# A change to a kernel

A Trainium2 kernel in raw Bass. Each change is traced through the code before it is run; then its result is given, and at the end why.

## The inputs

From the reference program:

~~~python
kernel_name = 'mk_gps_d1_gnn_r32_85af66'
~~~

The reference program's inputs, by name, type and shape:

~~~text
x: float32 [3125, 256]
src: int32 [50000]
dst: int32 [50000]
L0_gnn_W1: float32 [256, 128]
L0_gnn_b1: float32 [128]
L0_gnn_W2: float32 [128, 256]
L0_gnn_b2: float32 [256]
L0_mix_t: float32 [4]
L0_mix_w_qkv: float32 [256, 384]
L0_mix_mem_kv: float32 [2, 4, 32, 4]
L0_mix_w_out: float32 [128, 256]
L0_mix_b_out: float32 [256]
L0_mix_g_out: float32 [256]
L0_mix_g_pre: float32 [256]
L0_ffn_router_w: float32 [8, 256]
L0_ffn_w1: float32 [8, 256, 256]
L0_ffn_b1: float32 [8, 256]
L0_ffn_w2: float32 [8, 256, 256]
L0_ffn_b2: float32 [8, 256]
~~~

## The kernel

This version passes the check below. Parts that the changes do not touch are left out, as marked.

~~~python
from contextlib import ExitStack
import concourse.bass as bass
from concourse import mybir
ALU = mybir.AluOpType
ACT = mybir.ActivationFunctionType
AX = mybir.AxisListType
F32 = mybir.dt.float32
BF16 = mybir.dt.bfloat16
F16 = mybir.dt.float16
F32R = mybir.dt.float32r
I32 = mybir.dt.int32
P = 128
NODES, DIM, HID, EDGES = 3125, 256, 128, 50000
HEADS, HEAD_DIM, MEM = 4, 32, 4
EXPERTS = 8
W = 5
PT = 125
C = 5
SLOTS = C * W
# ... lines 20 to 23 left out
STEPS = 1024
CH = STEPS // P
KEYS = SLOTS * W
NO_NODE = 4000
NO_KEY = 1000.0
UNIT = 8
# ... lines 30 to 36 left out
BLOCK_ORDER = [*range(C - 1, -1, -1)]
AHEAD = 3
SUM_GROUPS = ((0, 1), (2, 3), (4,))
SG = len(SUM_GROUPS)
QKV = 3 * HID
ROW = DIM + 2 * EXPERTS
# ... lines 43 to 55 stand in the diff
        self.eng, self.sem, self.n, self.base = eng, sem, 0, 0
    def did(self, ins):
        ins.then_inc(self.sem, 1)
        self.n += 1
    def wait(self):
        self.eng.wait_ge(self.sem, self.base + self.n)
# ... lines 62 to 66 left out
def gps_layer(nc, x, src, dst, gnn_w1, gnn_b1, gnn_w2, gnn_b2, w_qkv, mem_kv, w_out, b_out, g_out,
              g_pre, router_w, moe_w1, moe_b1, moe_w2, moe_b2, out):
    ctx = ExitStack()
    with ctx:
        def sb(name, shape, dt, scope=ctx):
            return scope.enter_context(nc.sbuf_tensor(name, shape, dt))
        def sem(name):
            return ctx.enter_context(nc.semaphore(name))
        psA, psB, psC, psD = (ctx.enter_context(nc.psum_tensor(f"ps{n}", [P, 1024], F32)) for n in "ABCD")
        ident = sb("ident", [P, P], F32)
        ident_row = sb("ident_row", [P, P], F32)
        diag = sb("diag", [P, P], F16)
        second_scale = sb("second_scale", [P, SLOTS], F32)
        ident_col = sb("ident_col", [P, 1], F32)
        iota_j = sb("iota_j", [P, P, PAIR], BF16)
        acc = sb("acc", [P, SLOTS, DIM], F32)
# ... lines 83 to 89 left out
        scale = sb("scale", [P, 2, 2], F32)
        b1_all = sb("b1_all", [P, HID], F32)
        w2g = sb("w2g", [P, DIM], F32)
        stats = sb("stats", [P, SLOTS, 6], F32)
        mv = sb("mv", [P, SLOTS, 2], F32)
        rstd = sb("rstd", [P, SLOTS], F32)
# ... lines 96 to 99 left out
        wr = sb("wr", [P, 2, EXPERTS], F32)
# ... lines 101 to 107 left out
        COUNTS_BYTES = KEYS * P * 2
        HOT_BYTES = 2 * UNIT * 2 * P * 2
# ... lines 110 to 186 left out
        with ExitStack() as st:
            part2 = sb("part2", [P, 2, CH, W * HID], F16, st)
            post = sb("post", [P, W * HID], F32, st)
            aggT = sb("aggT", [P, W, P], F32, st)
# ... lines 191 to 197 left out
        expert_out = nc.dram_tensor("expert_out", [2 * NODES, DIM], F32).ap()
        kept = nc.dram_tensor("kept_counts", [SPILLED, P, P * KEYS], F16).ap()
        HS_SEL_BYTES = SLOTS * HID * 4 + CH * WINDOWS * 2 + 16
        with ExitStack() as st:
            w1_now = sb("w1_now", [P, 2, 2, 2, DIM], F32R, st)
            xs = sb("xs", [P, X_BUFS, 2, ROW], F32, st)
            sb("before_xT_hi", [P, HS_SEL_BYTES - 2 * 4 * DIM * 4 - X_BUFS * 2 * ROW * 4], mybir.dt.uint8, st)
            xT_hi = sb("xT_hi", [P, 2, 2, SLOT], F32R, st)
# ... lines 206 to 228 stand in the diff
            members = sb("members", [P, EXPERTS], F32, st)
            passed = sb("passed", [P, EXPERTS], BF16, st)
            region_at = sb("region_at", [P, EXPERTS], F32, st)
            logit = sb("logit", [P, W, EXPERTS], F32, st)
# ... lines 233 to 239 stand in the diff
            place_of = sb("place_of", [P, W, EXPERTS], F32, st)
            place_f = sb("place_f", [P, 2, W], F32, st)
            place = sb("place", [P, 2, SLOTS], I32, st)
            upto = sb("upto", [1, EXPERTS, EXPERTS], F32, st)
# ... lines 244 to 261 stand in the diff
        in_x = sem("in_x")
        in_w = sem("in_w")
        in_w1, in_w2 = sem("in_w1"), sem("in_w2")
# ... lines 265 to 302 left out
        attended_ok = sem("attended_ok")
# ... lines 304 to 310 stand in the diff
        summed = sem("summed")
        sums_out = sem("sums_out")
        sums_added = sem("sums_added")
# ... lines 314 to 319 stand in the diff
        w_hi_ok = sem("w_hi_ok")
        w_lo_ok = sem("w_lo_ok")
# ... lines 322 to 324 left out
        router_in = sem("router_in")
# ... lines 326 to 340 stand in the diff
        slots_high_ok = sem("slots_high_ok")
        slots_low_ok = sem("slots_low_ok")
        in_b2 = sem("in_b2")
        b2_added = sem("b2_added")
        w1_now_ok = sem("w1_now_ok")
        gate_row_ok = sem("gate_row_ok")
        gate_ok = sem("gate_ok")
# ... lines 348 to 354 stand in the diff
        first_back_ok = sem("first_back_ok")
        merged = sem("merged")
# ... lines 357 to 367 left out
        second_ok = sem("second_ok")
        stored = sem("stored")
        kept_ok = [sem(f"kept_ok{k}") for k in range(SPILLED)]
# ... lines 371 to 379 stand in the diff
        def sum_bank(g, d):
            return (psB[:, 0:512], psB[:, 512:1024], psC[:, 0:512])[g][:, 2 * HID * (d % 2):2 * HID * (d % 2) + 2 * HID]
# ... lines 382 to 388 left out
        def _(sp):
# ... lines 390 to 431 left out
            for k in range(SPILLED):
                sp.wait_ge(counts_ok, UNITS * (k + 1))
                sp.dma_start(kept[k], counts[:, k % BUFFERS].rearrange("p s j -> p (s j)")).then_inc(kept_ok[k], 16)
            for i in range(BUFFERS, CH):
                k = FIRST_ORDER.index(SECOND_ORDER[i])
                sp.wait_ge(kept_ok[k], 16)
                sp.wait_ge(summed, SG * (CH + i - BUFFERS + 1))
                sp.dma_start(counts[:, i % BUFFERS].rearrange("p s j -> p (s j)"),
# ... lines 440 to 460 stand in the diff
                for lo, hi in ((0, 112), (112, PT)):
                    sp.dma_start(back[lo:hi, c], back_v[lo:hi, c]).then_inc(back_in[c], 16)
            for c in range(C):
                sp.wait_ge(out_ready, c + 1)
# ... lines 465 to 470 left out
        def _(pool):
# ... lines 472 to 480 left out
            pool.iota(ident_row[:, :], [[1, P]], base=0, channel_multiplier=0, **kw).then_inc(consts, 1)
# ... lines 482 to 485 left out
# ... lines 486 to 506 stand in the diff
        @block.vector
        def _(v):
# ... lines 509 to 784 left out
# ... lines 785 to 791 stand in the diff
                st.wait()
                for d in range(W):
                    st.did(v.max_index(topi[0:PT, d, :], top[0:PT, d, :], logit[0:PT, d, :]))
                v.tensor_tensor(gap[0:PT], top[0:PT, :, 1], top[0:PT, :, 0], ALU.subtract).then_inc(logit_ok, 1)
                st.wait()
                for j in range(2):
                    st.did(v.tensor_tensor(pick[0:PT, j], ident_row[0:PT, 0:EXPERTS].unsqueeze(1).to_broadcast([PT, W, EXPERTS]),
# ... lines 799 to 810 stand in the diff
                                       row_of[0:PT, W * c:W * c + W].unsqueeze(2).to_broadcast([PT, W, EXPERTS]), ALU.mult, ALU.add).then_inc(weights_in_row, 1)
                st.wait()
# ... lines 813 to 819 stand in the diff
                v.tensor_tensor(passed[0:PT], passed[0:PT], members[0:PT], ALU.add).then_inc(members_ok, 1)
                st.did(v.tensor_tensor(picked[0:PT], pick[0:PT], place_of[0:PT].unsqueeze(1).to_broadcast([PT, 2, W, EXPERTS]), ALU.mult))
                st.wait()
                st.did(v.tensor_reduce(place_f[0:PT], picked[0:PT], AX.X, ALU.add))
                st.wait()
                v.tensor_copy(place[0:PT, :, W * c:W * c + W], place_f[0:PT]).then_inc(place_ok, 1)
            def second_layer(c):
# ... lines 827 to 835 stand in the diff
                    st.did(v.bn_stats(stats[0:PT, d, :], a[:, d, :]))
                st.wait()
                for d in range(W):
# ... lines 839 to 852 stand in the diff
                v.tensor_tensor(a, a, rows[0:PT, c, :, 0:DIM], ALU.add).then_inc(acc_tok_ok, 1)
# ... lines 854 to 870 left out
            st.did(v.tensor_tensor(upto[:], ident_row[0:1, 0:EXPERTS].unsqueeze(1).to_broadcast([1, EXPERTS, EXPERTS]),
                                   ident_row[0:1, 0:EXPERTS].unsqueeze(2).to_broadcast([1, EXPERTS, EXPERTS]), ALU.is_le))
# ... lines 873 to 940 stand in the diff
                    v.wait_ge(slots_high_ok, n + 1)
                    if n >= 2:
# ... lines 943 to 973 stand in the diff
# ... lines 974 to 978 left out
        def _(pe):
# ... lines 980 to 1145 left out
            def second_sums(i, lo, hi):
                if i >= BUFFERS and lo == 0:
                    pe.wait_ge(back_ok[FIRST_ORDER.index(SECOND_ORDER[i])], 16)
                for n in range(lo, hi):
                    add_sum(i % BUFFERS, SUM_LIST if i else BY_BLOCK, n, CH + i)
            def merge_transposed(c):
# ... lines 1152 to 1164 left out
                m.then_inc(merged, 1)
            def times_w2(c):
                pe.wait_ge(second_sums_ok, 2 * c + 2)
                if c:
# ... lines 1169 to 1183 stand in the diff
            def logits(c):
                pe.wait_ge(token_full_ok, 3 * c + 3)
                if c:
# ... lines 1187 to 1205 stand in the diff
            second_sums(5, 0, Q)
            merge_transposed(0)
# ... lines 1208 to 1214 stand in the diff
            second_sums(6, Q, 2 * Q)
            ranks(0)
            times_w2(1)
# ... lines 1218 to 1252 stand in the diff
                if t + 2 < MOE_TILES:
                    n = t + 2
                    pe.wait_ge(slots_in[n % X_BUFS], 16 * (n // X_BUFS + 1))
                    if n >= 2:
                        pe.wait_ge(slots_low_ok, n - 1)
                    for q in range(2):
                        for k in range(2):
# ... lines 1260 to 1265 stand in the diff
                    pe.wait_ge(slots_low_ok, n + 1)
                    for h in range(2):
                        at = 512 * h
# ... lines 1269 to 1273 left out
                                              (xT_hi, xT_lo)[b][:, n % 2, k, :], start=(i == 0 and k == 0), stop=(i == 2 and k == 1))
# ... lines 1275 to 1287 stand in the diff
                                              (w2_hi, w2_lo)[b][:, bass.ds(e, 1), k, :].rearrange("p a f -> p (a f)"), start=(i == 0 and k == 0), stop=(i == 2 and k == 1))
                        m.then_inc(down, 1)
        @block.scalar
        def _(act):
# ... lines 1292 to 1376 left out
            def second_high(i, g):
                sums_high(SECOND_ORDER[i], CH + i, g)
            def agg_copy(c):
                act.wait_ge(merged, C + c + 1)
                act.wait_ge(second_in, c + 1)
                if c == 0:
                    act.wait_ge(acc_mixed, SLOTS)
                act.copy(aggT[:, 0:4, 0:PT], psD[:, 0:4 * PT].rearrange("p (d q) -> p d q", d=4)).then_inc(second_sums_ok, 1)
                act.copy(aggT[:, 4, 0:PT], psD[:, 512:512 + PT]).then_inc(second_sums_ok, 1)
# ... lines 1386 to 1442 stand in the diff
                    act.wait_ge(slots_transposed, n + 1)
# ... lines 1444 to 1449 stand in the diff
                    act.copy(w1_now[:, n % 2], w1_split[:, :, bass.ds(e, 1), :, :].rearrange("p s a k f -> p s (a k) f")).then_inc(w1_now_ok, 1)
                    sa.did(act.copy(bias_now[:, n % 2, :], eb1[:, bass.ds(2 * e, 2)]))
                    sa.wait()
                if 0 <= t + 1 < MOE_TILES:
# ... lines 1454 to 1457 left out
                    for h in range(2):
                        act.wait_ge(upped, 2 * n + h + 1)
                        act.activation(g_sb[:, n % 2, h, :], psB[:, 512 * h:512 * h + SLOT], ACT.Gelu,
# ... lines 1461 to 1466 stand in the diff
# ... lines 1467 to 1484 left out
~~~

## The check

Each version is built for the chip and then run in the instruction-level simulator with its race detector on. The run must end, and the outputs must be finite and agree with the reference within bounds. A version can fail by a data race, a semaphore race, a deadlock, NaN or inf, wrong values, a read of memory that it has not written, or a refusal by the build. The simulator fills memory that was never written with NaN and refuses most reads of bytes that still belong to an earlier tile. The race detector takes semaphore waits and drains, with what follows from them, as order. Queue order serves between TensorE's matmuls and transposes, except in the row-tile case below; on another engine it does not order a compute instruction's write after an earlier compute instruction's read, whatever the distance. It also counts as data races, when nothing orders them, two engines on one PSUM bank and 32-partition quadrant, reads included; two matmuls from different row tiles of one tiling mode into one bank and quadrant; and two Pool instructions in which different Q7 cores both read or both write the same 16 partitions, the cores being counted from each operand's start partition. A wait on an engine's compute instruction covers its earlier compute instructions. Most reads of SBUF or PSUM bytes last written under another tensor's name are refused, padding included.

## Change 1, to the kernel above

~~~diff
--- before.py
+++ after.py
@@ -43,13 +43,23 @@
 SLOT = 256
 REGION = -(-NODES // SLOT) * SLOT
 MOE_TILES = (2 * NODES + EXPERTS * (SLOT - 1)) // SLOT
-X_BUFS = 4
+X_BUFS = 6
+Y_BUFS = 6
 SKIP = 8191
 assert SKIP >= 2 * NODES
 assert AHEAD + EDGE_TILES + WINDOWS - 1 <= STEPS and SLOTS * PT == NODES
 def chunks_of(c):
     first, last = AHEAD + PT * c, AHEAD + PT * c + PT - 1 + EDGE_TILES - 1
     return [*range(first // P, last // P + 1)]
+def full_tiles(blocks):
+    rows = 2 * PT * W * blocks
+    return -(-(rows - EXPERTS * (SLOT - 1)) // SLOT)
+STAGE_AT = (0, full_tiles(C - 2), full_tiles(C - 1), MOE_TILES)
+STAGES = len(STAGE_AT) - 1
+STAGE_BLOCKS = (C - 2, C - 1, C)
+MOST = MOE_TILES - STAGE_AT[-2]
+def stage_of(n):
+    return max(s for s in range(STAGES) if n >= STAGE_AT[s])
 TILE_GROUPS = [(n, min(4, SLOTS - n)) for n in range(0, SLOTS, 4)]
 class Steps:
     def __init__(self, eng, sem):
@@ -206,23 +216,23 @@
             g_sb = sb("g_sb", [P, 2, 2, SLOT], F32, st)
             h_hi = sb("h_hi", [P, 2, 2, SLOT], F32R, st)
             h_lo = sb("h_lo", [P, 2, 2, SLOT], F32R, st)
-            y = sb("y", [P, 3, 2, DIM], F32, st)
+            y_first = sb("y_first", [P, 3, 2, DIM], F32, st)
             sb("before_b2", [P, SUMS_BYTES - 4 * 4 * SLOT * 4 - 3 * 2 * DIM * 4], mybir.dt.uint8, st)
             b2_rows = sb("b2_rows", [P, EXPERTS, DIM], F32, st)
             xT_lo = sb("xT_lo", [P, 2, 2, SLOT], F32R, st)
             sb("before_w", [P, HS2_BYTES - EXPERTS * DIM * 4 - 4 * SLOT * 4], mybir.dt.uint8, st)
             with ExitStack() as raw:
-                w_raw = sb("w_raw", [P, 2, EXPERTS, 2, DIM], F32, raw)
+                w_raw = sb("w_raw", [P, 2, 2, EXPERTS, 2, DIM], F32, raw)
             with ExitStack() as last:
                 back = sb("back", [P, C, 2, W * DIM], F32, last)
             w_split = sb("w_split", [P, 2, 2, EXPERTS, 2, DIM], F32R, st)
-            w1_raw, w2_raw = w_raw[:, 0], w_raw[:, 1]
-            w1_split, w2_lo, w2_hi = w_split[:, :, 0], w_split[:, 0, 1], w_split[:, 1, 1]
-            sb("before_rows", [P, HOT_BYTES + 2 * COUNTS_BYTES - 4 * EXPERTS * 2 * DIM * 4 + 352], mybir.dt.uint8, st)
+            w1_raw, w2_raw = w_raw[:, 0, 0], w_raw[:, 1, 0]
+            w1_split, w2_lo, w2_hi = w_split[:, 0], w_split[:, 1, 0], w_split[:, 1, 1]
+            y_second = sb("y_second", [P, 3, 2, DIM], F32, st)
+            sb("before_rows", [P, HOT_BYTES + 2 * COUNTS_BYTES - 4 * EXPERTS * 2 * DIM * 4 - 3 * 2 * DIM * 4 + 352], mybir.dt.uint8, st)
             rows = sb("rows", [P, C, W, ROW], F32, st)
             tokT = sb("tokT", [P, 2, W * PT], F32, st)
             row_of = sb("row_of", [P, SLOTS], F32, st)
-            issued = sb("issued", [P, 2], F32, st)
             before = sb("before", [P, P], BF16, st)
             all_ones = sb("all_ones", [P, P], BF16, st)
             member = sb("member", [P, W, EXPERTS], BF16, st)
@@ -233,7 +243,8 @@
             top = sb("top", [P, W, 8], F32, st)
             topi = sb("topi", [P, W, 8], mybir.dt.uint32, st)
             gap = sb("gap", [P, W], F32, st)
-            odds = sb("odds", [P, W], F32, st)
+            half_gap = sb("half_gap", [P, W], F32, st)
+            shift = sb("shift", [P, W], F32, st)
             share = sb("share", [P, 2, W], F32, st)
             pick = sb("pick", [P, 2, W, EXPERTS], F32, st)
             picked = sb("picked", [P, 2, W, EXPERTS], F32, st)
@@ -244,18 +255,22 @@
             tiles_f = sb("tiles_f", [1, EXPERTS], F32, st)
             tiles_i = sb("tiles_i", [1, EXPERTS], I32, st)
             tiles_n = sb("tiles_n", [1, EXPERTS], F32, st)
+            tiles_new = sb("tiles_new", [1, EXPERTS], F32, st)
             tiles_sq = sb("tiles_sq", [1, EXPERTS, EXPERTS], F32, st)
             tiles_end = sb("tiles_end", [1, EXPERTS], F32, st)
-            past_e = sb("past_e", [1, MOE_TILES, EXPERTS], F32, st)
-            past_n = sb("past_n", [1, MOE_TILES, EXPERTS], F32, st)
-            tile_e = sb("tile_e", [1, MOE_TILES], F32, st)
-            tile_n = sb("tile_n", [1, MOE_TILES], F32, st)
-            tile_at_r = sb("tile_at_r", [1, MOE_TILES], F32, st)
+            tiles_step = sb("tiles_step", [1, EXPERTS], F32, st)
+            taken = sb("taken", [1, EXPERTS], F32, st)
+            given = sb("given", [1, EXPERTS + 1], F32, st)
+            past_e = sb("past_e", [1, MOST, EXPERTS], F32, st)
+            past_n = sb("past_n", [1, MOST, EXPERTS], F32, st)
+            tile_e = sb("tile_e", [1, MOST], F32, st)
+            tile_n = sb("tile_n", [1, MOST], F32, st)
+            tile_at_r = sb("tile_at_r", [1, MOST], F32, st)
             tab_e = sb("tab_e", [1, MOE_TILES], I32, st)
             tab_r = sb("tab_r", [1, MOE_TILES], I32, st)
             bias_now = sb("bias_now", [P, 2, 2], F32, st)
             gate = sb("gate", [P, 2, 2], F32, st)
-            to_row = sb("to_row", [P, 3, 2], I32, st)
+            to_row = sb("to_row", [P, Y_BUFS, 2], I32, st)
         pads = sem("pads")
         consts = sem("consts")
         in_edges = sem("in_edges")
@@ -304,7 +319,6 @@
         attended_norm_ok = sem("attended_norm_ok")
         acc_mixed = sem("acc_mixed")
         acc_scaled = sem("acc_scaled")
-        spread_issued = sem("spread_issued")
         hot_ready = sem("hot_ready")
         built = sem("built")
         counts_ok = sem("counts_ok")
@@ -314,6 +328,7 @@
         sums_high_ok = sem("sums_high_ok")
         sums_low_ok = sem("sums_low_ok")
         tok_ok = sem("tok_ok")
+        token_scale_ok = sem("token_scale_ok")
         token_full_ok = sem("token_full_ok")
         zeros_ok = sem("zeros_ok")
         zeroed = sem("zeroed")
@@ -326,15 +341,16 @@
         router_ok = sem("router_ok")
         logit_in = sem("logit_in")
         logit_ok = sem("logit_ok")
-        prob_exp = sem("prob_exp")
+        prob_tanh = sem("prob_tanh")
         member_ok = sem("member_ok")
         members_ok = sem("members_ok")
         weights_in_row = sem("weights_in_row")
         rank_in = sem("rank_in")
         place_ok = sem("place_ok")
         total_in = sem("total_in")
+        total_used = sem("total_used")
         table_ok = sem("table_ok")
-        spread = sem("spread")
+        spread = [sem(f"spread{s}") for s in range(STAGES)]
         tok_transposed = sem("tok_transposed")
         slots_in = [sem(f"slots_in{b}") for b in range(X_BUFS)]
         slots_transposed = sem("slots_transposed")
@@ -348,7 +364,7 @@
         upped = sem("upped")
         down = sem("down")
         y_ok = sem("y_ok")
-        returned = [sem(f"returned{b}") for b in range(3)]
+        returned = [sem(f"returned{b}") for b in range(Y_BUFS)]
         back_in = [sem(f"back_in{c}") for c in range(C)]
         out_ready = sem("out_ready")
         acc_tok_ok = sem("acc_tok_ok")
@@ -371,9 +387,23 @@
         back_ok = [sem(f"back_ok{k}") for k in range(SPILLED)]
         block = ctx.enter_context(nc.Block())
         TOKEN_PARTS = ((0, 0, W, psA[:, 0:W * P]), (1, 0, 3, psA[:, W * P:8 * P]), (1, 3, W, psC[:, 512:512 + 2 * P]))
-        LOGITS, RANKS, TOTAL = psC[0:PT, 768:768 + W * EXPERTS], psC[0:PT, 832:832 + W * EXPERTS], psC[0:1, 896:896 + EXPERTS]
+        LAST_TOKEN_PARTS = ((0, 0, W, psD[:, 0:W * P]), (1, 0, 3, psD[:, W * P:8 * P]), (1, 3, W, psD[:, 0:2 * P]))
+        DOWN_WIDE = 8
+        def logits_of(c):
+            return (psD if c == C - 1 else psC)[0:PT, 768:768 + W * EXPERTS]
+        def ranks_of(c):
+            return (psD if c == C - 1 else psC)[0:PT, 832:832 + W * EXPERTS]
+        def total_of(s):
+            return (psD if s == STAGES - 1 else psC)[0:1, 896:896 + EXPERTS]
+        def y_of(t):
+            return (y_first, y_second)[t % Y_BUFS // 3][:, t % 3]
+        def down_out(t, q):
+            at = 512 * q if t < DOWN_WIDE else 512 * (t % 2)
+            return (psC if t < DOWN_WIDE or q == 0 else psD)[:, at:at + DIM]
         NODE_ORDER = (4, 0, 1, 2, 3)
-        def w2_out(d):
+        def w2_out(c, d):
+            if c == C - 1:
+                return psD[0:PT, DIM * d:DIM * d + DIM] if d < 4 else psC[0:PT, 0:DIM]
             return psA[0:PT, DIM * d:DIM * d + DIM] if d < 4 else psD[0:PT, 640:640 + DIM]
         x_v = x.rearrange("(c p m) f -> p c (m f)", p=PT, m=W)
         acc_v = acc[:, :, :].rearrange("p (c m) f -> p c (m f)", m=W)
@@ -440,21 +470,24 @@
                              kept[k]).then_inc(back_ok[k], 16)
             sp.wait_ge(summed, SG * (2 * CH - 1))
             sp.dma_start(w1_raw.rearrange("p e k f -> p (e k) f"), moe_w1.rearrange("e (k p) f -> p (e k) f", p=P)).then_inc(in_w1, 16)
+            sp.wait_ge(summed, SG * 2 * CH)
             sp.dma_start(w2_raw.rearrange("p e k f -> p (e k) f"), moe_w2.rearrange("e (k p) f -> p (e k) f", p=P)).then_inc(in_w2, 16)
             sp.wait_ge(merged, 2 * C)
             sp.dma_start(b2_rows[:, :, :].rearrange("p e f -> p (e f)"),
                          moe_b2.rearrange("(a e) f -> a (e f)", a=1).to_broadcast([P, EXPERTS * DIM])).then_inc(in_b2, 16)
-            sp.wait_ge(table_ok, 2)
-            sp.wait_ge(spread, 16 * 2 * SLOTS)
             for n in range(MOE_TILES):
+                if n in STAGE_AT:
+                    s = STAGE_AT.index(n)
+                    sp.wait_ge(table_ok, 2 * s + 2)
+                    sp.wait_ge(spread[s], 16 * 2 * W * (STAGE_BLOCKS[s] if s == 0 else 1))
                 at = sp.value_load(tab_r[0:1, n:n + 1], min_val=0, max_val=EXPERTS * REGION)
                 if n >= X_BUFS:
                     sp.wait_ge(slots_transposed, n - X_BUFS + 1)
                     sp.wait_ge(gate_ok, n - X_BUFS + 1)
                     sp.wait_ge(gate_row_ok, n - X_BUFS + 1)
                 sp.dma_start(xs[:, n % X_BUFS], slots[bass.ds(at, SLOT), :].rearrange("(p q) f -> p q f", q=2)).then_inc(slots_in[n % X_BUFS], 16)
-            for b in range(3):
-                sp.wait_ge(returned[b], 32 * ((MOE_TILES - b + 2) // 3))
+            for b in range(Y_BUFS):
+                sp.wait_ge(returned[b], 32 * ((MOE_TILES - b + Y_BUFS - 1) // Y_BUFS))
             back_v = expert_out.rearrange("(j c p m) f -> p c j (m f)", j=2, p=PT, m=W)
             out_v = out.rearrange("(c p m) f -> p c (m f)", p=PT, m=W)
             for c in range(C):
@@ -486,21 +519,25 @@
             pool.wait_ge(acc_mixed, SLOTS)
             pool.iota(row_of[:, :].rearrange("p (c m) -> p c m", m=W), [[PT * W, C], [1, W]], base=-SKIP, channel_multiplier=W, **kw).then_inc(consts, 1)
             pool.wait_ge(zeroed, 16 * (EXPERTS + 1))
-            for c in range(C):
+            def spread_block(c):
+                s = max(0, c - (C - STAGES))
                 pool.wait_ge(weights_in_row, 2 * c + 2)
                 pool.wait_ge(place_ok, c + 1)
                 for d in range(W):
                     for j in range(2):
                         n = W * c + d
                         pool.indirect_dma_start(slots[:, :], bass.IndirectOffsetOnAxis(place[0:PT, j, n:n + 1], 0), rows[0:PT, c, d, :],
-                                                None).then_inc(spread, 16)
-            pool.memset(issued[:, :], 0.0).then_inc(spread_issued, 1)
+                                                None).then_inc(spread[s], 16)
+            for c in range(C - 1):
+                spread_block(c)
             for t in range(MOE_TILES):
+                if t == 3:
+                    spread_block(C - 1)
                 pool.wait_ge(gate_row_ok, t + 1)
                 for q in range(2):
                     pool.wait_ge(y_ok, 2 * t + q + 1)
-                    pool.indirect_dma_start(expert_out[:, :], bass.IndirectOffsetOnAxis(to_row[:, t % 3, q:q + 1], 0), y[:, t % 3, q, :], None,
-                                            bounds_check=2 * NODES - 1, oob_is_err=False).then_inc(returned[t % 3], 16)
+                    pool.indirect_dma_start(expert_out[:, :], bass.IndirectOffsetOnAxis(to_row[:, t % Y_BUFS, q:q + 1], 0), y_of(t)[:, q, :], None,
+                                            bounds_check=2 * NODES - 1, oob_is_err=False).then_inc(returned[t % Y_BUFS], 16)
         CONSTS = 9
         FIRST = 9
         assert FIRST + P // UNIT == SLOTS
@@ -785,7 +822,7 @@
             st.did(v.tensor_scalar(second_scale[0:PT, :], dinv[0:PT, :], scale[0:PT, 1, 1:2], None, ALU.mult))
             def router(c):
                 v.wait_ge(logit_in, c + 1)
-                st.did(v.tensor_copy(logit[0:PT], LOGITS.rearrange("p (n e) -> p n e", e=EXPERTS)))
+                st.did(v.tensor_copy(logit[0:PT], logits_of(c).rearrange("p (n e) -> p n e", e=EXPERTS)))
                 st.wait()
                 for d in range(W):
                     st.did(v.max(top[0:PT, d, :], logit[0:PT, d, :]))
@@ -799,12 +836,9 @@
                                            topi[0:PT, :, j:j + 1].to_broadcast([PT, W, EXPERTS]), ALU.is_equal))
                 st.wait()
                 v.tensor_tensor(member[0:PT], pick[0:PT, 0], pick[0:PT, 1], ALU.add).then_inc(member_ok, 1)
-                v.wait_ge(prob_exp, c + 1)
-                st.did(v.tensor_scalar(gap[0:PT], odds[0:PT], 1.0, None, ALU.add))
-                st.wait()
-                st.did(v.reciprocal(share[0:PT, 0], gap[0:PT]))
-                st.wait()
-                st.did(v.tensor_tensor(share[0:PT, 1], odds[0:PT], share[0:PT, 0], ALU.mult))
+                v.wait_ge(prob_tanh, c + 1)
+                for j in range(2):
+                    st.did(v.tensor_scalar(share[0:PT, j], half_gap[0:PT], 0.5 - j, 0.5, ALU.mult, ALU.add))
                 st.wait()
                 st.did(v.tensor_tensor(picked[0:PT], pick[0:PT], share[0:PT].unsqueeze(3).to_broadcast([PT, 2, W, EXPERTS]), ALU.mult))
                 v.scalar_tensor_tensor(rows[0:PT, c, :, DIM + EXPERTS:ROW], pick[0:PT, 1], float(NODES),
@@ -813,7 +847,7 @@
                 v.tensor_tensor(rows[0:PT, c, :, DIM:DIM + EXPERTS], picked[0:PT, 0], picked[0:PT, 1], ALU.add).then_inc(weights_in_row, 1)
             def slot_places(c):
                 v.wait_ge(rank_in, c + 1)
-                st.did(v.tensor_tensor(place_of[0:PT], RANKS.rearrange("p (n e) -> p n e", e=EXPERTS),
+                st.did(v.tensor_tensor(place_of[0:PT], ranks_of(c).rearrange("p (n e) -> p n e", e=EXPERTS),
                                        region_at[0:PT].unsqueeze(1).to_broadcast([PT, W, EXPERTS]), ALU.add))
                 st.did(v.tensor_reduce(members[0:PT], member[0:PT].rearrange("p n e -> p e n"), AX.X, ALU.add))
                 st.wait()
@@ -827,9 +861,11 @@
                 a = acc[0:PT, W * c:W * c + W, :]
                 if c == 0:
                     v.wait_ge(acc_mixed, SLOTS)
+                else:
+                    v.wait_ge(tok_ok, W * c)
                 v.wait_ge(second_in, c + 2)
                 for d in NODE_ORDER:
-                    v.scalar_tensor_tensor(a[:, d, :], w2_out(d), second_scale[0:PT, W * c + d:W * c + d + 1], a[:, d, :],
+                    v.scalar_tensor_tensor(a[:, d, :], w2_out(c, d), second_scale[0:PT, W * c + d:W * c + d + 1], a[:, d, :],
                                            ALU.mult, ALU.add).then_inc(second_ok, 1)
                 v.wait_ge(second_ok, W * (c + 1))
                 for d in range(W):
@@ -839,14 +875,11 @@
                     st.did(v.bn_aggr(mv[0:PT, d, :], stats[0:PT, d, :]))
                 st.wait()
                 v.tensor_scalar(small[0:PT, 2, 0:W], mv[0:PT, 0:W, 1], 1e-5, None, ALU.add).then_inc(var_ok, 1)
-            def tokens(c):
-                a = acc[0:PT, W * c:W * c + W, :]
-                tok = rows[0:PT, c]
+            def token_scale(c):
                 v.wait_ge(std_ok, c + 3)
                 st.did(v.reciprocal(rstd[0:PT, 0:W], small[0:PT, 3, 0:W]))
                 st.wait()
-                for d in range(W):
-                    v.tensor_scalar(tok[:, d, 0:DIM], a[:, d, :], mv[0:PT, d, 0:1], rstd[0:PT, d:d + 1], ALU.subtract, ALU.mult).then_inc(tok_ok, 1)
+                v.scalar_tensor_tensor(shift[0:PT, :], mv[0:PT, 0:W, 0], -1.0, rstd[0:PT, 0:W], ALU.mult, ALU.mult).then_inc(token_scale_ok, 1)
             def add_tokens(c):
                 a = acc[0:PT, W * c:W * c + W, :]
                 v.wait_ge(tok_ok, W * (c + 1))
@@ -873,68 +906,83 @@
             st.wait()
             sums_done(5, 0)
             second_layer(0)
-            tokens(0)
+            token_scale(0)
             sums_done(5, 1)
             sums_done(5, 2)
             add_tokens(0)
+            st.did(v.memset(given[:], 0.0))
+            def total_read(s):
+                v.wait_ge(total_in, s + 1)
+                v.tensor_scalar(tiles_f[:], total_of(s), 1.0 / SLOT, 0.498 if s == STAGES - 1 else -0.498, ALU.mult, ALU.add).then_inc(total_used, 1)
+            def table(s):
+                quota = STAGE_AT[s + 1] - STAGE_AT[s]
+                now = slice(STAGE_AT[s], STAGE_AT[s + 1])
+                pe_, pn_, te_, tn_, ta_ = past_e[:, 0:quota], past_n[:, 0:quota], tile_e[:, 0:quota], tile_n[:, 0:quota], tile_at_r[:, 0:quota]
+                v.wait_ge(total_used, s + 1)
+                st.did(v.tensor_copy(tiles_i[:], tiles_f[:]))
+                st.wait()
+                st.did(v.tensor_copy(tiles_n[:], tiles_i[:]))
+                st.wait()
+                st.did(v.tensor_tensor(tiles_new[:], tiles_n[:], given[:, 0:EXPERTS], ALU.subtract))
+                st.did(v.tensor_tensor(tiles_step[:], given[:, 1:EXPERTS + 1], tiles_n[:], ALU.subtract))
+                st.wait()
+                st.did(v.tensor_tensor(tiles_sq[:], upto[:], tiles_new[:, :].unsqueeze(1).to_broadcast([1, EXPERTS, EXPERTS]), ALU.mult))
+                st.wait()
+                st.did(v.tensor_reduce(tiles_end[:], tiles_sq[:], AX.X, ALU.add))
+                st.wait()
+                st.did(v.tensor_tensor(pe_, tiles_end[:, :].unsqueeze(1).to_broadcast([1, quota, EXPERTS]),
+                                       ident_row[0:1, 0:quota].unsqueeze(2).to_broadcast([1, quota, EXPERTS]), ALU.is_le))
+                st.did(v.tensor_tensor(taken[:], tiles_new[:], tiles_end[:], ALU.subtract))
+                st.wait()
+                st.did(v.tensor_reduce(te_, pe_, AX.X, ALU.add))
+                st.did(v.tensor_tensor(pn_, pe_, tiles_step[:, :].unsqueeze(1).to_broadcast([1, quota, EXPERTS]), ALU.mult))
+                st.did(v.tensor_scalar(taken[:], taken[:], float(quota), 0.0, ALU.add, ALU.max))
+                st.wait()
+                v.tensor_scalar(tab_e[:, now], te_, EXPERTS - 1.0, None, ALU.min).then_inc(table_ok, 1)
+                st.did(v.tensor_reduce(tn_, pn_, AX.X, ALU.add))
+                st.did(v.tensor_tensor(taken[:], taken[:], tiles_new[:], ALU.min))
+                st.wait()
+                st.did(v.scalar_tensor_tensor(tn_, ident_row[0:1, 0:quota], given[:, 0:1], tn_, ALU.add, ALU.add))
+                st.did(v.tensor_scalar(ta_, te_, float(REGION), None, ALU.mult))
+                st.wait()
+                st.did(v.scalar_tensor_tensor(ta_, tn_, float(SLOT), ta_, ALU.mult, ALU.add))
+                st.did(v.tensor_tensor(given[:, 0:EXPERTS], given[:, 0:EXPERTS], taken[:], ALU.add))
+                st.wait()
+                v.tensor_scalar(tab_r[:, now], ta_, float(EXPERTS * REGION), None, ALU.min).then_inc(table_ok, 1)
+            def w1_low(half):
+                part = slice(EXPERTS // 2 * half, EXPERTS // 2 * half + EXPERTS // 2)
+                v.wait_ge(w_hi_ok, half + 1)
+                v.tensor_tensor(w1_split[:, 0, part], w1_raw[:, part], w1_split[:, 1, part].bitcast(F32), ALU.subtract).then_inc(w_lo_ok, 1)
             router(0)
             sums_done(6, 0)
             slot_places(0)
             second_layer(1)
-            tokens(1)
             sums_done(6, 1)
+            token_scale(1)
             sums_done(6, 2)
             add_tokens(1)
             router(1)
+            slot_places(1)
             second_layer(2)
-            slot_places(1)
-            tokens(2)
             sums_done(7, 0)
+            token_scale(2)
             add_tokens(2)
+            w1_low(0)
             router(2)
-            second_layer(3)
             sums_done(7, 1)
             slot_places(2)
-            tokens(3)
+            second_layer(3)
+            total_read(0)
+            token_scale(3)
+            table(0)
             sums_done(7, 2)
-            add_tokens(3)
+            w1_low(1)
+            second_layer(4)
             router(3)
-            second_layer(4)
+            token_scale(4)
             slot_places(3)
-            tokens(4)
-            add_tokens(4)
-            router(4)
-            slot_places(4)
-            v.wait_ge(total_in, 1)
-            st.did(v.tensor_scalar(tiles_f[:], TOTAL, 1.0 / SLOT, 0.498, ALU.mult, ALU.add))
-            st.wait()
-            st.did(v.tensor_copy(tiles_i[:], tiles_f[:]))
-            st.wait()
-            st.did(v.tensor_copy(tiles_n[:], tiles_i[:]))
-            st.wait()
-            st.did(v.tensor_tensor(tiles_sq[:], upto[:], tiles_n[:, :].unsqueeze(1).to_broadcast([1, EXPERTS, EXPERTS]), ALU.mult))
-            st.wait()
-            st.did(v.tensor_reduce(tiles_end[:], tiles_sq[:], AX.X, ALU.add))
-            st.wait()
-            st.did(v.tensor_tensor(past_e[:], tiles_end[:, :].unsqueeze(1).to_broadcast([1, MOE_TILES, EXPERTS]),
-                                   ident_row[0:1, 0:MOE_TILES].unsqueeze(2).to_broadcast([1, MOE_TILES, EXPERTS]), ALU.is_le))
-            st.wait()
-            st.did(v.tensor_reduce(tile_e[:], past_e[:], AX.X, ALU.add))
-            st.did(v.tensor_tensor(past_n[:], past_e[:], tiles_n[:, :].unsqueeze(1).to_broadcast([1, MOE_TILES, EXPERTS]), ALU.mult))
-            st.wait()
-            v.tensor_scalar(tab_e[:], tile_e[:], EXPERTS - 1.0, None, ALU.min).then_inc(table_ok, 1)
-            st.did(v.tensor_reduce(tile_n[:], past_n[:], AX.X, ALU.add))
-            st.wait()
-            st.did(v.tensor_tensor(tile_n[:], ident_row[0:1, 0:MOE_TILES], tile_n[:], ALU.subtract))
-            st.did(v.tensor_scalar(tile_at_r[:], tile_e[:], float(REGION), None, ALU.mult))
-            st.wait()
-            st.did(v.scalar_tensor_tensor(tile_at_r[:], tile_n[:], float(SLOT), tile_at_r[:], ALU.mult, ALU.add))
-            st.wait()
-            v.tensor_scalar(tab_r[:], tile_at_r[:], float(EXPERTS * REGION), None, ALU.min).then_inc(table_ok, 1)
-            v.wait_ge(table_ok, 2)
-            v.wait_ge(spread_issued, 1)
-            v.wait_ge(w_hi_ok, 1)
-            v.tensor_tensor(w1_split[:, 0], w1_raw, w1_split[:, 1].bitcast(F32), ALU.subtract).then_inc(w_lo_ok, 1)
+            v.wait_ge(w_hi_ok, 3)
+            v.tensor_tensor(w2_lo, w2_raw, w2_hi.bitcast(F32), ALU.subtract).then_inc(w_lo_ok, 1)
             for t in range(-2, MOE_TILES):
                 if t + 2 < MOE_TILES:
                     n = t + 2
@@ -943,31 +991,43 @@
                         v.wait_ge(upped, 2 * n - 2)
                     v.tensor_tensor(xT_lo[:, n % 2], psA[:, 512 * (n % 2):512 * (n % 2) + 512].rearrange("p (k s) -> p k s", k=2),
                                     xT_hi[:, n % 2].bitcast(F32), ALU.subtract).then_inc(slots_low_ok, 1)
-                if t == -1:
-                    v.wait_ge(w_hi_ok, 2)
-                    v.tensor_tensor(w2_lo, w2_raw, w2_hi.bitcast(F32), ALU.subtract).then_inc(w_lo_ok, 1)
                 if t >= 0:
+                    stage = stage_of(t)
+                    if t in STAGE_AT:
+                        v.wait_ge(table_ok, 2 * stage + 2)
                     e = v.value_load(tab_e[0:1, t:t + 1], min_val=0, max_val=EXPERTS - 1)
-                    if t >= 3:
-                        v.wait_ge(returned[t % 3], 32 * (t // 3))
-                    v.tensor_scalar(to_row[:, t % 3, :], xs[:, t % X_BUFS, :, bass.ds(e + (DIM + EXPERTS), 1)].rearrange("p q a -> p (q a)"), float(SKIP), None,
+                    if t >= Y_BUFS:
+                        v.wait_ge(returned[t % Y_BUFS], 32 * (t // Y_BUFS))
+                    v.tensor_scalar(to_row[:, t % Y_BUFS, :], xs[:, t % X_BUFS, :, bass.ds(e + (DIM + EXPERTS), 1)].rearrange("p q a -> p (q a)"), float(SKIP), None,
                                     ALU.add).then_inc(gate_row_ok, 1)
                     v.tensor_copy(gate[:, t % 2, :], xs[:, t % X_BUFS, :, bass.ds(DIM + e, 1)].rearrange("p q a -> p (q a)")).then_inc(gate_ok, 1)
                 if 0 <= t + 1 < MOE_TILES:
                     n = t + 1
                     v.wait_ge(hidden_high_ok, n + 1)
                     v.tensor_tensor(h_lo[:, n % 2], g_sb[:, n % 2], h_hi[:, n % 2].bitcast(F32), ALU.subtract).then_inc(hidden_low_ok, 1)
+                if t == -1:
+                    total_read(1)
+                    router(4)
                 if t >= 0:
                     v.wait_ge(gate_ok, t + 1)
                     if t == 0:
                         v.wait_ge(in_b2, 16)
                     for q in range(2):
                         v.wait_ge(down, 2 * t + q + 1)
-                        v.tensor_tensor(y[:, t % 3, q, :], (psC, psD)[q][:, 512 * (t % 2):512 * (t % 2) + DIM],
+                        v.tensor_tensor(y_of(t)[:, q, :], down_out(t, q),
                                         b2_rows[:, bass.ds(e, 1), :].rearrange("p a f -> p (a f)"), ALU.add).then_inc(b2_added, 1)
                     for q in range(2):
                         v.wait_ge(b2_added, 2 * t + q + 1)
-                        v.tensor_scalar(y[:, t % 3, q, :], y[:, t % 3, q, :], gate[:, t % 2, q:q + 1], None, ALU.mult).then_inc(y_ok, 1)
+                        v.tensor_scalar(y_of(t)[:, q, :], y_of(t)[:, q, :], gate[:, t % 2, q:q + 1], None, ALU.mult).then_inc(y_ok, 1)
+                if t == 0:
+                    slot_places(4)
+                if t == 2:
+                    table(1)
+                if t == 4:
+                    total_read(2)
+                    table(2)
+                if DOWN_WIDE <= t and t % 2 == 0 and (t - DOWN_WIDE) // 2 < 2:
+                    add_tokens(C - 2 + (t - DOWN_WIDE) // 2)
             for c in range(C):
                 a = acc_v[0:PT, c]
                 v.wait_ge(acc_tok_ok, c + 1)
@@ -1169,15 +1229,19 @@
                     pe.wait_ge(second_ok, W * c)
                     pe.wait_ge(token_full_ok, 3 * c)
                 for d in NODE_ORDER:
-                    m = pe.matmul(w2_out(d), aggT[:, d, 0:PT], w2g[:], start=True, stop=True)
+                    m = pe.matmul(w2_out(c, d), aggT[:, d, 0:PT], w2g[:], start=True, stop=True)
                 m.then_inc(second_in, 1)
-            def token_transposes(c):
-                pe.wait_ge(tok_ok, W * (c + 1))
-                if c:
-                    pe.wait_ge(token_full_ok, 3 * c)
-                    pe.wait_ge(members_ok, c)
-                for j in range(2 * W):
-                    o = psA[:, P * j:P * j + PT] if j < 8 else psC[:, 512 + P * (j - 8):512 + P * (j - 8) + PT]
+            def token_transposes(c, js):
+                if js[0] == 0:
+                    pe.wait_ge(tok_ok, W * (c + 1))
+                    if c:
+                        pe.wait_ge(token_full_ok, 3 * c)
+                        pe.wait_ge(members_ok, c)
+                for j in js:
+                    if c == C - 1:
+                        o = psD[:, P * (j % 8):P * (j % 8) + PT]
+                    else:
+                        o = psA[:, P * j:P * j + PT] if j < 8 else psC[:, 512 + P * (j - 8):512 + P * (j - 8) + PT]
                     m = pe.transpose(o, rows[0:PT, c, j % W, P * (j // W):P * (j // W) + P], ident[0:PT, 0:PT])
                 m.then_inc(tok_transposed, 1)
             THREE = ((0, 0), (0, 1), (1, 0))
@@ -1187,19 +1251,24 @@
                     pe.wait_ge(members_ok, c)
                 for d in range(W):
                     for k in range(2):
-                        m = pe.matmul(LOGITS[:, EXPERTS * d:EXPERTS * d + EXPERTS], tokT[:, k, PT * d:PT * d + PT], wr[:, k, :], start=(k == 0), stop=(k == 1))
+                        m = pe.matmul(logits_of(c)[:, EXPERTS * d:EXPERTS * d + EXPERTS], tokT[:, k, PT * d:PT * d + PT], wr[:, k, :], start=(k == 0), stop=(k == 1))
                 m.then_inc(logit_in, 1)
             def ranks(c):
                 pe.wait_ge(member_ok, c + 1)
-                pe.matmul(RANKS, before[0:PT, 0:PT], member[0:PT, :, :].rearrange("p n e -> p (n e)"), start=True, stop=False, skip_group_check=True)
+                pe.matmul(ranks_of(c), before[0:PT, 0:PT], member[0:PT, :, :].rearrange("p n e -> p (n e)"), start=True, stop=False, skip_group_check=True)
                 if c:
                     pe.wait_ge(members_ok, c)
-                    pe.matmul(RANKS.rearrange("p (n e) -> p n e", e=EXPERTS), all_ones[0:PT, 0:PT], passed[0:PT, :].unsqueeze(1).to_broadcast([PT, W, EXPERTS]),
+                    pe.matmul(ranks_of(c).rearrange("p (n e) -> p n e", e=EXPERTS), all_ones[0:PT, 0:PT], passed[0:PT, :].unsqueeze(1).to_broadcast([PT, W, EXPERTS]),
                               start=False, stop=False, skip_group_check=True)
                 for d in range(W - 1):
-                    m = pe.matmul(RANKS[:, EXPERTS * (d + 1):].rearrange("p (n e) -> p n e", e=EXPERTS), all_ones[0:PT, 0:PT],
+                    m = pe.matmul(ranks_of(c)[:, EXPERTS * (d + 1):].rearrange("p (n e) -> p n e", e=EXPERTS), all_ones[0:PT, 0:PT],
                                   member[0:PT, d:d + 1, :].to_broadcast([PT, W - 1 - d, EXPERTS]), start=False, stop=d == W - 2, skip_group_check=True)
                 m.then_inc(rank_in, 1)
+            def totals(s):
+                pe.wait_ge(members_ok, STAGE_BLOCKS[s])
+                if s:
+                    pe.wait_ge(total_used, s)
+                pe.matmul(total_of(s), all_ones[0:PT, 0:1], passed[0:PT, :], start=True, stop=True).then_inc(total_in, 1)
             Q = SLOTS
             for i in range(C):
                 second_sums(i, 0, 5 * Q)
@@ -1208,7 +1277,7 @@
             second_sums(5, Q, 2 * Q)
             times_w2(0)
             second_sums(5, 2 * Q, 5 * Q)
-            token_transposes(0)
+            token_transposes(0, range(2 * W))
             second_sums(6, 0, Q)
             logits(0)
             merge_transposed(1)
@@ -1218,35 +1287,31 @@
             second_sums(6, 2 * Q, 3 * Q)
             merge_transposed(2)
             second_sums(6, 3 * Q, 4 * Q)
-            token_transposes(1)
+            token_transposes(1, range(2 * W))
             second_sums(6, 4 * Q, 5 * Q)
             logits(1)
             times_w2(2)
-            second_sums(7, 0, Q)
             ranks(1)
+            second_sums(7, 0, 2 * Q)
             merge_transposed(3)
-            second_sums(7, Q, 2 * Q)
-            token_transposes(2)
+            token_transposes(2, range(2 * W))
             second_sums(7, 2 * Q, 3 * Q)
             logits(2)
-            times_w2(3)
             second_sums(7, 3 * Q, 4 * Q)
             ranks(2)
+            times_w2(3)
+            totals(0)
             second_sums(7, 4 * Q, 5 * Q)
-            token_transposes(3)
             merge_transposed(4)
+            token_transposes(3, range(2 * W))
+            times_w2(4)
             logits(3)
-            times_w2(4)
             ranks(3)
-            token_transposes(4)
-            logits(4)
-            ranks(4)
-            pe.wait_ge(members_ok, C)
-            pe.matmul(TOTAL, all_ones[0:PT, 0:1], passed[0:PT, :], start=True, stop=True).then_inc(total_in, 1)
-            pe.wait_ge(w_lo_ok, 1)
-            pe.wait_ge(table_ok, 2)
-            pe.wait_ge(token_full_ok, 3 * C)
-            pe.wait_ge(second_ok, W * C)
+            token_transposes(4, range(8))
+            pe.wait_ge(token_full_ok, 3 * C - 1)
+            token_transposes(4, range(8, 2 * W))
+            pe.wait_ge(w_lo_ok, 2)
+            pe.wait_ge(token_full_ok, 3 * (C - 1))
             def expert_of(n):
                 return pe.value_load(tab_e[0:1, n:n + 1], min_val=0, max_val=EXPERTS - 1)
             for t in range(-2, MOE_TILES):
@@ -1260,6 +1325,13 @@
                             at = 512 * (n % 2) + SLOT * k + P * q
                             m = pe.transpose(psA[:, at:at + P], xs[:, n % X_BUFS, q, P * k:P * k + P], ident[:, :])
                     m.then_inc(slots_transposed, 1)
+                if t == -2:
+                    totals(1)
+                    logits(4)
+                if t == 0:
+                    ranks(4)
+                if t == 2:
+                    totals(2)
                 if 0 <= t + 1 < MOE_TILES:
                     n = t + 1
                     pe.wait_ge(w1_now_ok, n + 1)
@@ -1275,13 +1347,21 @@
                         m.then_inc(upped, 1)
                 if t >= 0:
                     if t == 0:
-                        pe.wait_ge(w_lo_ok, 2)
+                        pe.wait_ge(w_lo_ok, 3)
+                        pe.wait_ge(second_ok, W * C)
+                        pe.wait_ge(total_used, 2)
+                    if t in STAGE_AT:
+                        pe.wait_ge(table_ok, 2 * stage_of(t) + 2)
                     e = expert_of(t)
                     pe.wait_ge(hidden_low_ok, t + 1)
-                    if t >= 2:
-                        pe.wait_ge(y_ok, 2 * t - 2)
+                    if 0 < t < DOWN_WIDE + 2:
+                        pe.wait_ge(b2_added, 2 * min(t, DOWN_WIDE))
+                    if t >= DOWN_WIDE + 2:
+                        pe.wait_ge(b2_added, 2 * t - 2)
+                    if t == DOWN_WIDE:
+                        pe.wait_ge(total_used, STAGES)
                     for q in range(2):
-                        o = (psC, psD)[q][:, 512 * (t % 2):512 * (t % 2) + DIM]
+                        o = down_out(t, q)
                         for i, (a, b) in enumerate(THREE):
                             for k in range(2):
                                 m = pe.matmul(o, (h_hi, h_lo)[a][:, t % 2, k, P * q:P * q + P],
@@ -1386,57 +1466,78 @@
             def std(c):
                 act.wait_ge(var_ok, c + 2)
                 act.activation(small[0:PT, 3, 0:W], small[0:PT, 2, 0:W], ACT.Sqrt).then_inc(std_ok, 1)
-            def token_copies(c):
-                act.wait_ge(tok_transposed, c + 1)
+            def token_copies(c, parts=TOKEN_PARTS):
                 if c:
                     act.wait_ge(logit_in, c)
-                for k, d0, d1, ps in TOKEN_PARTS:
+                for k, d0, d1, ps in parts:
+                    if (k, d0) == (0, 0):
+                        act.wait_ge(tok_transposed, c + 1)
                     act.copy(tokT[:, k, PT * d0:PT * d1].rearrange("p (d q) -> p d q", q=PT),
                              ps.rearrange("p (d q) -> p d q", q=P)[:, :, 0:PT]).then_inc(token_full_ok, 1)
-            def odds_exp(c):
+            def tokens(c):
+                a = acc[0:PT, W * c:W * c + W, :]
+                act.wait_ge(token_scale_ok, c + 1)
+                for d in range(W):
+                    act.activation(rows[0:PT, c, d, 0:DIM], a[:, d, :], ACT.Identity, bias=shift[0:PT, d:d + 1],
+                                   scale=rstd[0:PT, d:d + 1]).then_inc(tok_ok, 1)
+            def gap_tanh(c):
                 act.wait_ge(logit_ok, c + 1)
-                act.activation(odds[0:PT], gap[0:PT], ACT.Exp).then_inc(prob_exp, 1)
+                act.activation(half_gap[0:PT], gap[0:PT], ACT.Tanh, scale=-0.5).then_inc(prob_tanh, 1)
             for i in range(C):
                 for g in range(SG):
                     second_high(i, g)
+            def w1_high(half):
+                part = slice(EXPERTS // 2 * half, EXPERTS // 2 * half + EXPERTS // 2)
+                act.wait_ge(in_w1, 16)
+                act.copy(w1_split[:, 1, part], w1_raw[:, part]).then_inc(w_hi_ok, 1)
+            act.preload_act_table(ACT.Sqrt)
             agg_copy(0)
             second_high(5, 0)
             std(0)
+            tokens(0)
             second_high(5, 1)
             second_high(5, 2)
             token_copies(0)
-            odds_exp(0)
+            act.preload_act_table(ACT.Tanh)
+            gap_tanh(0)
             agg_copy(1)
+            act.preload_act_table(ACT.Sqrt)
             second_high(6, 0)
             std(1)
+            second_high(6, 1)
+            tokens(1)
             agg_copy(2)
-            second_high(6, 1)
             token_copies(1)
             second_high(6, 2)
-            odds_exp(1)
+            act.preload_act_table(ACT.Tanh)
+            gap_tanh(1)
+            act.preload_act_table(ACT.Sqrt)
+            second_high(7, 0)
             std(2)
             agg_copy(3)
-            second_high(7, 0)
+            tokens(2)
             token_copies(2)
-            odds_exp(2)
+            w1_high(0)
+            act.preload_act_table(ACT.Tanh)
+            gap_tanh(2)
+            second_high(7, 1)
+            act.preload_act_table(ACT.Sqrt)
             std(3)
-            second_high(7, 1)
+            tokens(3)
             second_high(7, 2)
+            w1_high(1)
+            agg_copy(4)
             token_copies(3)
-            agg_copy(4)
-            odds_exp(3)
             std(4)
-            token_copies(4)
-            odds_exp(4)
-            act.wait_ge(in_w1, 16)
-            act.copy(w1_split[:, 1], w1_raw).then_inc(w_hi_ok, 1)
+            act.preload_act_table(ACT.Gelu)
+            gap_tanh(3)
+            tokens(4)
+            token_copies(4, LAST_TOKEN_PARTS[0:2])
             act.wait_ge(in_w2, 16)
             act.copy(w2_hi, w2_raw).then_inc(w_hi_ok, 1)
-            act.wait_ge(merged, 2 * C)
-            act.preload_act_table(ACT.Gelu)
+            act.wait_ge(tok_transposed, C + 1)
+            token_copies(4, LAST_TOKEN_PARTS[2:3])
             act.wait_ge(router_ok, 2)
-            act.wait_ge(table_ok, 2)
-            act.wait_ge(spread, 16 * 2 * SLOTS)
             for t in range(-2, MOE_TILES):
                 if t + 2 < MOE_TILES:
                     n = t + 2
@@ -1444,6 +1545,8 @@
                     if n >= 2:
                         act.wait_ge(upped, 2 * n - 2)
                     act.copy(xT_hi[:, n % 2], psA[:, 512 * (n % 2):512 * (n % 2) + 512].rearrange("p (k s) -> p k s", k=2)).then_inc(slots_high_ok, 1)
+                    if n in STAGE_AT:
+                        act.wait_ge(table_ok, 2 * stage_of(n) + 2)
                     e = act.value_load(tab_e[0:1, n:n + 1], min_val=0, max_val=EXPERTS - 1)
                     if n == 0:
                         act.wait_ge(w_lo_ok, 1)
@@ -1461,6 +1564,8 @@
                                        bias=bias_now[:, n % 2, h:h + 1]).then_inc(hidden_ok, 1)
                     act.wait_ge(hidden_ok, 2 * n + 2)
                     act.copy(h_hi[:, n % 2], g_sb[:, n % 2]).then_inc(hidden_high_ok, 1)
+                if t == -2:
+                    gap_tanh(4)
 _INS = ['x', 'src', 'dst', 'L0_gnn_W1', 'L0_gnn_b1', 'L0_gnn_W2', 'L0_gnn_b2', 'L0_mix_w_qkv', 'L0_mix_mem_kv', 'L0_mix_w_out',
         'L0_mix_b_out', 'L0_mix_g_out', 'L0_mix_g_pre', 'L0_ffn_router_w', 'L0_ffn_w1', 'L0_ffn_b1', 'L0_ffn_w2', 'L0_ffn_b2']
 _OUTS = [((NODES, DIM), 'float32')]
~~~

### Trace

**Step 1. The diff in order.**
- Constants: `X_BUFS` 6, `Y_BUFS` 6, stage tables, `MOST`.
- SBUF: `y` becomes `y_first`/`y_second`; `w_raw`/`w_split` re-indexed; `issued` removed; `half_gap`, `shift`, `tiles_new`, `tiles_step`, `taken`, `given` added; `to_row` has 6 slots.
- Semaphores: `token_scale_ok`, `prob_tanh`, `total_used`, `spread[3]`, `returned[6]`; `spread_issued` removed.
- PSUM: block 4 logits, ranks, transposes and the last total go to psD; `w2_out(4, 4)` goes to psC bank 0; `down_out` added.
- SP: `w2_raw` load waits for all sums; xs loads are gated per stage.
- Pool: block 4 is spread at t == 3.
- DVE: softmax by tanh, `token_scale`, `table(s)`, `w1_low(half)`; `router(4)` at t == -1, `slots_places(4)` at t == 0 (named `slot_places`), tables at t == 2 and 4.
- PE: `logits(4)`, `ranks(4)`, `totals(s)` move into the loop.
- ACT: `tokens`, `w1_high`, `gap_tanh`; `gap_tanh(4)` inside the loop at t == -2.

**Step 2. Stage constants.** MOE_TILES = (6250 + 2040)//256 = 32. full_tiles(3) = ceil(1710/256) = 7 and full_tiles(4) = ceil(2960/256) = 12. STAGE_AT = (0, 7, 12, 32), STAGES 3, MOST 20. The spread counts are 16·2·5·3 = 480, then 160 and 160. `s = max(0, c - 2)` sends blocks 0–2, 3, 4 to stages 0, 1, 2, so the counts agree.

**Step 3. Table arithmetic.** An offset of -0.498 with rounding to nearest gives the floor, so only full tiles are issued early. tn = t + given[0] + Σ(given[e+1] − tiles_n[e]) telescopes to t + given[E] − Σ new. `taken` becomes min(max(quota − start, 0), new). Is `given` overwritten while it is read? The `tn_` read is `st.did` and `st.wait()` precedes the `given` write. That closes it.

**Step 4. Weight bytes.** w1 raw/lo occupies 0–16 KiB, w1 hi 16–32, w2 raw/lo 32–48, w2 hi 48–64. w1 hi is now written during the last sums. With a hot area of 8192 bytes first, counts buffer 0 ends at 40192, clear of chunk 7 in buffer 1. The placement of these buffers lies in left-out lines, so nothing is concluded. `w2_raw` waits for `summed` 48. y_second ends at 71680, leaving 864 bytes of padding, which is positive.

**Step 5. Half-ready w1.** ACT at n == 0 waits only for `w_lo_ok` 1, yet copies an expert from either half. Is the second half ready? ACT first waits for `slots_transposed` 1, which PE issues after `pe.wait_ge(w_lo_ok, 2)`. The order follows through that chain.

**Step 6. Scalars for `tokens`.** rstd and shift are read by ACT. DVE rewrites them in `token_scale(c)` after `second_layer(c)`, which waits for `tok_ok` W·c. Closed. `bias=shift[...]` and `scale=rstd[...]` are [P, 1] operands, which the Trainium skill's ScalarE activation LUT page allows. share = 0.5·tanh(−gap/2) + 0.5 and its complement equal the two-way softmax.

**Step 7. PSUM.** `times_w2(4)` writes psC bank 0 and psD. It waits for `second_sums_ok` 10, and ACT's `agg_copy(4)` comes after `second_high(7, 2)`. The DVE read is covered if `merge_transposed(4)` waits for chunk 7's low sums, a left-out line. `token_transposes(4, range(8))` waits for `tok_ok` 25, so `second_layer(4)` has read psD. The part at j = 8, 9 waits for `token_full_ok` 14, and ACT then waits for `tok_transposed` 6. `token_transposes(3)` into psC bank 1 follows `total_read(0)`, because its `tok_ok` 20 depends on `token_scale(3)`, which comes later on DVE.

**Step 8. Do the engines reach the loop?** DVE `router(3)` needs `logit_in` 4, from PE `logits(3)` after `times_w2(4)`. That needs `token_full_ok` 12, from ACT `token_copies(3)` after `agg_copy(4)`; `sums_done(7, 2)` is earlier on DVE. ACT `gap_tanh(3)` follows `std(4)`, whose `var_ok` comes from `second_layer(4)`, before `router(3)`. `tokens(4)` needs `token_scale(4)` after `router(3)`. `w_hi_ok` 3 comes after these on ACT. No cycle appears here among the printed lines.

**Step 9. Loop start, t = -2.**
- PE transposes tiles 0 (`slots_transposed` 1), then issues `totals(1)` and `logits(4)`, so `logit_in` reaches 5. PE goes on to t = -1 and transposes tile 1.
- ACT with n = 0 copies xT_hi (`slots_high_ok` = 1), waits for `table_ok` 2, and writes w1_now and the bias. `0 <= t + 1` is false. Then `if t == -2: gap_tanh(4)` executes `act.wait_ge(logit_ok, 5)`.
- DVE with n = 0 waits for `slots_high_ok` 1, writes xT_lo, and ends the iteration.

**Step 10. Who raises `logit_ok` to 5?** The only printed increment is in `router(c)`, on the `gap` subtraction, once per call. Calls for c = 0..3 give 4 before the loop. The fifth, `router(4)`, stands on DVE under `if t == -1`.

**Step 11. Can DVE reach it?** At t = -1, n = 1, DVE first executes `v.wait_ge(slots_high_ok, n + 1)`, that is 2. The second increment is ACT's copy for n = 1, in ACT's t = -1 iteration, behind the `gap_tanh(4)` wait. Even past that, `v.wait_ge(hidden_high_ok, n + 1)` with n = 0 needs 1, which ACT's Gelu section also produces at t = -1. Both stand before `router(4)`. Could another instruction supply them? `slots_high_ok` and `hidden_high_ok` are incremented only by those ACT copies. ACT waits for DVE's `router(4)` and DVE waits for ACT's t = -1 work. The cycle closes with exact counts: `logit_ok` 4 against 5, `slots_high_ok` 1 against 2.

**Step 12. Remaining places.** PE `ranks(4)` at t == 0 needs `member_ok` 5, also from `router(4)`, so PE stops too. `table(1)` at t == 2 would come before ACT and PE need tile 7. `down_out` with `b2_added` 2·min(t, 8) would cover psC reuse for t < 10. Pool's block 4 spread at t == 3 follows `slot_places(4)` at t == 0. The last three of these are not reached.

**Step 13. Weighing.** Unseen layout and merge waits could hide a race, but only as a possibility. The ACT–DVE cycle is independent of timing and data and arises at the first loop iteration. The forecast is that the run stops with ACT, DVE, then PE, SP and Pool waiting for ever.

Verdict before the run: it deadlocks (chance of passing: 4 in 100).

### Result

The version deadlocked.

~~~text
DeadlockException: Deadlock detected!
simulate(): machine quiescent with 31 timeline(s) still parked — deadlock:
  core 0 I-11643: parked on SemWait { wait: SyncWait { sync_type: semaphore, id: 170, ant_name: Some("logit_ok"), wait_mode: sem_ge_imm, wait_value: Some(5), wait_reg: None }, receive_overhead_ns: 8 }
  core 0 I-223: parked on SemWait { wait: SyncWait { sync_type: semaphore, id: 197, ant_name: Some("gate_ok"), wait_mode: sem_ge_imm, wait_value: Some(1), wait_reg: None }, receive_overhead_ns: 0 }
  core 0 I-2462: parked on SemWait { wait: SyncWait { sync_type: semaphore, id: 191, ant_name: Some("slots_high_ok"), wait_mode: sem_ge_imm, wait_value: Some(2), wait_reg: None }, receive_overhead_ns: 7 }
[cut]
~~~

## Trying a fix

Steps 9 to 11 found it: the parked `logit_ok` 5 is ACT's `gap_tanh(4)`, the parked `slots_high_ok` 2 is DVE's at t = -1. The message is cut. The tanh must follow ACT's t = -1 work, which keeps `router(4)` where the change put it.

~~~diff
--- before.py
+++ after.py
@@ -1565,5 +1565,5 @@
                     act.wait_ge(hidden_ok, 2 * n + 2)
                     act.copy(h_hi[:, n % 2], g_sb[:, n % 2]).then_inc(hidden_high_ok, 1)
-                if t == -2:
+                if t == -1:
                     gap_tanh(4)
 _INS = ['x', 'src', 'dst', 'L0_gnn_W1', 'L0_gnn_b1', 'L0_gnn_W2', 'L0_gnn_b2', 'L0_mix_w_qkv', 'L0_mix_mem_kv', 'L0_mix_w_out',
~~~

ACT now raises `slots_high_ok` to 2 and `hidden_high_ok` to 1 before it waits for `logit_ok` 5, so DVE reaches `router(4)`, and `prob_tanh` 5 follows. `upped` 2 needs only `slots_low_ok` 1, from t = -2. PE's `ranks(4)` then gets `member_ok` 5. The risk lies in what the deadlock hid: loads of `slots` beside the later spread, the tables of stages 1 and 2, and the reuse of psC and psD, whose printed counts agree. Chance of passing: 77 in 100.

The patched version passed the check.

The run confirms that the cycle is gone and that no hidden fault fails this check; the patched version was not run on a chip. The patch cures the fault: the last tanh now follows ACT's t = -1 Gelu. "Must" is too strong, since `router(4)` at DVE's t = -2 would also break the cycle. The forecast's "only" is false: `upped` 2 also needs `pe.wait_ge(w1_now_ok, n + 1)`.

## Why change 1 failed

On ACT and DVE a wait holds back everything later on the engine's stream, and here each engine's increment lay behind its own wait for the other's. Before the change, `router(4)` and `odds_exp(4)` stood ahead of the tile loop, so neither waited for an iteration of it. The Trainium skill's page on debugging hangs lists unsatisfiable semaphore waits among the causes of a hang, so a chip would hang as well (not run).

The trace in hindsight. The verdict before the run was right, and steps 9 to 11 decided it. One detail of step 1 is false: `totals(0)` stands before the tile loop, and only `totals(1)` and `totals(2)` are in it. That does not touch the cycle. The stage constants 7, 12 and 32, the spread counts 480, 160 and 160, and the 864 bytes of padding recount correctly. The message confirms step 8's reading that ACT and DVE reach the tile loop. Steps 4 and 7 left the placement of the counts buffers and the waits of `merge_transposed(4)` open because those lines are left out. The pass of the patched version shows that neither failed this check, and it settles nothing about a chip.

To carry over. When a handshake between two engines is moved into a software-pipelined loop, write down each engine's iteration and position for the wait and for its increment, and check that no wait earlier on the producer's stream needs, directly or through another engine, anything the consumer does after its own wait.
